# A change to a kernel

A Trainium2 kernel in Tile. Each change is traced through the code before it is run; then its result is given, and at the end why.

## The inputs

From the reference program:

~~~python
kernel_name = 'mk_adj_preln_d2_adj_128_7406d0'
~~~

The reference program's inputs, by name, type and shape:

~~~text
x: float32 [16, 1024, 128]
adj: float32 [16, 1024, 1024]
nodemask: int32 [16, 1024]
L0_gnn_Wq: float32 [128, 128]
L0_gnn_bq: float32 [128]
L0_gnn_Wk: float32 [128, 128]
L0_gnn_bk: float32 [128]
L0_gnn_Wv: float32 [128, 128]
L0_gnn_bv: float32 [128]
L0_gnn_Wo: float32 [128, 128]
L0_gnn_bo: float32 [128]
L1_gnn_Wr1: float32 [128, 128]
L1_gnn_Wx1: float32 [128, 128]
L1_gnn_b1: float32 [128]
L1_gnn_g1: float32 [128]
L1_gnn_be1: float32 [128]
L1_gnn_Wr2: float32 [128, 128]
L1_gnn_Wx2: float32 [128, 128]
L1_gnn_b2: float32 [128]
L1_gnn_g2: float32 [128]
L1_gnn_be2: float32 [128]
L1_gnn_Wr3: float32 [128, 128]
L1_gnn_Wx3: float32 [128, 128]
L1_gnn_b3: float32 [128]
L1_gnn_g3: float32 [128]
L1_gnn_be3: float32 [128]
L1_gnn_Wl: float32 [384, 128]
L1_gnn_bl: float32 [128]
~~~

## The kernel

This version passes the check below. Parts that the changes do not touch are left out, as marked.

~~~python
import math
from contextlib import ExitStack
from functools import partial
import concourse.bass as bass
import concourse.tile as tile
from concourse import mybir
from concourse.masks import make_identity, make_upper_triangular
from concourse._compat import with_exitstack
F32 = mybir.dt.float32
BF = mybir.dt.bfloat16
F16 = mybir.dt.float16
U8 = mybir.dt.uint8
I32 = mybir.dt.int32
# ... lines 14 to 16 left out
PSUM = bass.MemoryType.PSUM
DRAM = bass.MemoryType.DRAM
P = 128
LN_EPS = 1e-5
# ... lines 21 to 27 left out
def swept(ctx: ExitStack, tc: tile.TileContext, t: dict, out: bass.AP, flag: bass.AP):
    nc = tc.nc
    x, adj, nodemask = t["x"], t["adj"], t["nodemask"]
    B, N, D = x.shape
    H = 8
    HD = D // H
    NB = N // P
    HB = NB // 2
    HN = N // 2
    const = ctx.enter_context(tc.tile_pool(name="const", bufs=1))
    dram = ctx.enter_context(tc.tile_pool(name="dram", bufs=1, space=DRAM))
# ... lines 39 to 41 left out
    aT_d = [[dram.tile([P, NB, HN], F32, name=f"aT_d{b}_{c}") for c in range(2)] for b in range(B)]
    ident = const.tile([P, P], F32, name="ident")
    make_identity(nc, ident)
    ident_bf = const.tile([P, P], BF, name="ident_bf")
    nc.vector.tensor_copy(ident_bf, ident)
    ones = const.tile([P, P], F32, name="ones")
    nc.vector.memset(ones, 1.0)
    ln_eps = const.tile([P, 1], F32, name="ln_eps")
    nc.vector.memset(ln_eps, LN_EPS)
    def bcast_vec(where, name):
        v = where.tile([P, D], F32, name=f"bc_{name}")
        nc.sync.dma_start(v, t[name].partition_broadcast(P))
        return v
    def mid(ap, n):
        return ap.unsqueeze(1).to_broadcast([P, n, ap.shape[-1]])
    def last(ap, d):
        return ap.unsqueeze(2).to_broadcast([P, ap.shape[-1], d])
# ... lines 59 to 77 stand in the diff
            ps_tile.rearrange("p k d -> p (k d)"), ones3, pieces.unsqueeze(1).to_broadcast([3, n, D]),
            start=True, stop=False,
        )
    mr_d = [dram.tile([P, NB, N], BF, name=f"mr_d{b}") for b in range(B)]
    kill = const.tile([P, B, NB], F32, name="kill")
    mf = const.tile([P, B * NB], F32, name="mf")
    shared = ctx.enter_context(tc.tile_pool(name="shared", bufs=1))
    def edges(L, b, c, queue, where):
        turn = ((L * B + b) * 2 + c) % 4
        aT = where.tile([P, NB, HN], F32, name=f"aT_{L}_{b}_{c}", tag=f"aT{turn}", bufs=1)
        queue.dma_start(aT, aT_d[b][c])
        mrs = []
        for h in range(2):
            mr = shared.tile([P, HB, HN], BF, name=f"mr_{L}_{b}_{c}_{h}", tag="mr", bufs=4)
            queue.dma_start(mr, mr_d[b][:, h * HB : (h + 1) * HB, c * HN : (c + 1) * HN])
            mrs.append(mr)
        return aT, mrs
    def masks(aT, mrs):
        def piece(h, j):
            part = aT[:, h * HB + j : h * HB + j + 2, :].rearrange("p j n -> p (j n)")
            nc.vector.scalar_tensor_tensor(
                part, mrs[h][:, j : j + 2, :].rearrange("p j n -> p (j n)"), 0.0, part, ALU.is_equal, ALU.mult
            )
        return [partial(piece, h, j) for h in range(2) for j in range(0, HB, 2)]
    mf2 = const.tile([P, B * NB], F32, name="mf2")
    bn_eps = const.tile([P, 1], F32, name="bn_eps")
    nc.vector.memset(bn_eps, BN_EPS)
    norms = const.tile([P, 3, 2], F32, name="norms")
    minus_half = const.tile([P, NB], F32, name="minus_half")
    nc.vector.memset(minus_half, -0.5)
    ps_s = ctx.enter_context(tc.tile_pool(name="ps_s", bufs=2, space=PSUM))
    ps_o = ctx.enter_context(tc.tile_pool(name="ps_o", bufs=1, space=PSUM))
    ps_m = ctx.enter_context(tc.tile_pool(name="ps_m", bufs=1, space=PSUM))
    ps_d = ctx.enter_context(tc.tile_pool(name="ps_d", bufs=1, space=PSUM))
    ahead = {}
    def first_part(p1):
        pool = p1.enter_context(tc.tile_pool(name="p1", bufs=2))
        one = p1.enter_context(tc.tile_pool(name="p1one", bufs=1))
# ... lines 116 to 145 stand in the diff
        own = one.tile([P, 2], F32, name="own")
        nc.vector.tensor_reduce(
            own,
            ident.rearrange("p (j g d) -> p g j d", g=2, d=HD),
            AX.XY,
            ALU.add,
# ... lines 152 to 187 stand in the diff
                        dst[:, j, :], src[:, j, :], AF.Relu, bias=rs[:, 1, j : j + 1], scale=rs[:, 0, j : j + 1]
                    )
        def prepare(b):
# ... lines 191 to 223 stand in the diff
                    nc.tensor.matmul(
                        pv[:, i, :], hT[:, n : n + P], wts["Wv"], start=False, stop=(i == HB - 1)
                    )
                yield "evict"
# ... lines 228 to 240 stand in the diff
                yield from what(1)
            yield "half 0"
            qTs.append(pool.tile([P, 2, HN], F32, name=f"qT_{b}_1", tag="qT"))
            yield True
            yield from query(1)
        def conclude(b, c, acc, xt):
            yield False
            cx = small.tile([P, HB, H, HD], F32, name=f"cx_{b}_{c}", tag="cx", bufs=1)
            oTs = []
            for g in range(2):
                oT = small.tile([P, HN], F32, name=f"oT_{b}_{c}_{g}", tag="oT", bufs=2)
                nc.scalar.copy(oT, acc[g])
                oTs.append(oT)
            for g in range(2):
                yield True
                on = ps_m.tile([P, HB, 4, 32], F32, name=f"on_{b}_{c}_{g}", tag="m")
                for i in range(HB):
                    nc.tensor.transpose(
                        on[:, i, :, :].rearrange("p h d -> p (h d)"), oTs[g][:, i * P : (i + 1) * P], ident
                    )
                yield "evict by VectorE"
                rd = small.tile([P, HB, 4], F32, name=f"rd_{b}_{c}_{g}", tag="rd", bufs=2)
                nc.vector.reciprocal(rd.unsqueeze(3), on[:, :, :, HD : HD + 1])
# ... lines 264 to 284 left out
            part = xt[:, c * HB : (c + 1) * HB, :]
# ... lines 286 to 291 left out
        def begin_sage():
# ... lines 293 to 298 left out
            for i in range(2):
                ys.append(shared.tile([P, NB, D + 1], F32, name=f"y_{i}", tag="xin", bufs=3))
# ... lines 301 to 303 left out
            for what in (incoming_first, given):
                for c in range(2):
                    yield True
                    yield from what(0, 0, c, hT, "y")
        ready = {}
        beside = []
        def take_on(steps, at):
            beside.insert(at, [steps, next(steps)])
        def go_on_with(*kinds):
            for steps in beside[::-1] if kinds == ("first",) else beside:
                if steps[1] in kinds:
                    steps[1] = next(steps[0], None)
                    if steps[1] is None:
                        beside.remove(steps)
                    return
        def attention():
            late = None
            def values(acc, v1, m, g, es, ws):
                for j in range(4):
                    nc.tensor.matmul(
                        acc[g][32 * j : 32 * j + 32, :], v1[:, m, 2 * j + g, :],
                        ws[j // 2][:, j % 2, :], start=(m == 0), stop=False,
                    )
                for j in range(4):
                    nc.tensor.matmul(
# ... lines 329 to 345 stand in the diff
                b, c, m = turns[i]
                a = tiles.pop(i)
                pa = ps_m.tile([P, 512], F32, name=f"pa_{b}_{c}_{m}", tag="m")
                for k in range(HB):
                    nc.tensor.transpose(pa[:, k * P : (k + 1) * P], a[:, k, :], ident)
                yield
                aT = pool.tile([P, 1, HN], F32, name=f"aT_{b}_{c}_{m}", tag="aT", bufs=3)
                nc.scalar.copy(aT[:, 0, :], pa)
                nc.sync.dma_start(aT_d[b][c][:, m, :], aT[:, 0, :])
                nomask = pool.tile([P, 4, HN], BF, name=f"nomask_{b}_{c}_{m}", tag="nomask", bufs=3)
                nc.scalar.activation(
                    nomask[:, 0, :], aT[:, 0, :], AF.Relu, bias=1.0, scale=-1e38, accum_out=zeros[:, i : i + 1]
                )
                for r in range(1, 4):
# ... lines 360 to 375 stand in the diff
                    if c == 0:
                        xt, qTs, kT, v1 = ready.pop(b)
                    acc = [ps_o.tile([P, HN], F32, name=f"acc_{b}_{c}_{g}", tag=f"acc{g}") for g in range(2)]
                    if c == 0 and b + 1 < B:
                        take_on(prepare(b + 1), len(beside))
                    if c == 1 and b + 1 == B:
                        take_on(begin_sage(), len(beside))
                if c == 1 and m == HB + 1:
                    load_x(b + 2)
                load(i + 3)
                aT, nomask = tiles.pop(i)
                for g in range(2):
                    scs = [
                        ps_s.tile([P, 2, HN], F32, name=f"sc_{b}_{c}_{m}_{g}_{q}", tag="sc")
                        for q in range(2)
                    ]
                    for j in range(4):
                        for r in range(4):
                            rows, to = slice(32 * r, 32 * r + 32), 32 * ((r + j) % 4)
# ... lines 395 to 398 left out
                    for j in range(4):
                        rows = slice(32 * j, 32 * j + 32)
                        nc.tensor.matmul(
                            scs[j // 2][:, j % 2, :], kT[rows, mm], qTs[c][rows, g, :],
                            start=False, stop=True, tile_position=(32 * j, 0),
                        )
                    go_on_with(f"half {c}")
                    if g == 0:
                        go_on_with("first")
                        turning = turn_over(i + 2)
                        next(turning, None)
                    else:
# ... lines 411 to 416 stand in the diff
                        nc.scalar.activation(e, scs[q], AF.Exp, scale=1.0 / math.sqrt(HD))
                        es.append(e)
                    go_on_with("evict by VectorE")
                    for q in range(2):
                        w = pool.tile([P, 2, HN], F32, name=f"w_{b}_{c}_{m}_{g}_{q}", tag="w", bufs=4)
                        nc.vector.tensor_tensor(w, es[q], aT.to_broadcast([P, 2, HN]), ALU.mult)
                        ws.append(w)
                    late = (acc, v1, m, g, es, ws)
                    if m == 0 and g == 0 and i > 0:
                        take_on(conclude(*done), 1 if c == 0 else 0)
                        go_on_with(False)
                    go_on_with("evict")
                    if g == 0:
                        next(turning, None)
                    go_on_with(False)
                    yield
                done = (b, c, acc, xt)
            values(*late)
            assert not beside
            ready["last"] = conclude(*done)
        upto = one.tile([P, P], BF, name="upto")
        make_upper_triangular(nc, upto, 1.0, diag=True)
        beyond = one.tile([P, P], BF, name="beyond")
        make_upper_triangular(nc, beyond, 1.0, diag=False)
        one_bf = one.tile([P, 1], BF, name="one_bf")
        nc.vector.memset(one_bf, 1.0)
        changed = one.tile([P, NB * B], F32, name="changed")
        MAGIC = 1.5 * 2.0**23
        def each(ap):
            return ap.unsqueeze(1).to_broadcast([P, B, P])
        def each_half(ap):
            return ap.unsqueeze(1).to_broadcast([P, B // 2, P])
        def dilation():
            rks = [shared.tile([P, B // 2, N + 2], BF, name=f"rk{i}", tag=f"aT{i}") for i in range(2)]
            for rk in rks:
                nc.gpsimd.memset(rk[:, :, 0:2], 0)
            def rk(b, lo, hi):
                return rks[b // (B // 2)][:, b % (B // 2), lo:hi]
            blocks = {}
            def open_block(k):
                left = small.tile([P, B], F32, name=f"left_{k}", tag="left", bufs=2)
                right = signs[:, k, 1, :]
                if k == 0:
                    nc.vector.memset(left, 0.0)
                if k == NB - 1:
# ... lines 462 to 473 stand in the diff
                if n1 < N:
                    nc.scalar.activation(
                        rk(b, 2 + n1, N + 2), ad[:, n1:], AF.Sign, accum_out=blocks[k][1][:, b : b + 1]
                    )
            def fetch_removed(k, b):
                if k > 0:
                    gl = shared.tile([P, N], BF, name=f"gl_{k}_{b}", tag="gl", bufs=2)
                    nc.sync.dma_start(gl[:, : k * P], mr_d[b][:, k, : k * P])
                    blocks[k][3][b] = gl
            def survive(k, b):
                if k > 0:
                    part = rk(b, 2, 2 + k * P)
                    nc.vector.scalar_tensor_tensor(
                        part, part, 0.0, blocks[k][3].pop(b)[:, : k * P], ALU.add, ALU.is_gt,
                        accum_out=blocks[k][0][:, b : b + 1],
                    )
            def last_two(k):
                for b in (B - 2, B - 1):
# ... lines 492 to 500 stand in the diff
                n0 = k * P
                n1 = n0 + P
                left, right = blocks[k][:2]
                dgs = [rks[i][:, :, 2 + n0 : 2 + n1] for i in range(2)]
                halves = [slice(0, B // 2), slice(B // 2, B)]
                up = shared.tile([P, B, P], BF, name=f"up_{k}", tag="mr", bufs=4)
                go_on = shared.tile([P, B, P], BF, name=f"go_on_{k}", tag="mr", bufs=4)
                nc.gpsimd.memset(go_on, 1.0)
                nc.gpsimd.memset(go_on[:, :, 0:1], 0.0)
                for dg, hb in zip(dgs, halves):
                    nc.vector.tensor_tensor(up[:, hb, :], dg, each_half(upto), ALU.mult)
                next(late, None)
                yield 1.3, 1
                w = shared.tile([P, B, P], F16, name=f"w_{k}", tag="mr", bufs=4)
                pd = None
                for hb in halves:
# ... lines 517 to 522 left out
                    next(late, None)
# ... lines 524 to 526 left out
                valid = shared.tile([P, B, P], BF, name=f"valid_{k}", tag="mr", bufs=4)
                cs = small.tile([P, 6, B], F32, name=f"cs_{k}", tag="cs", bufs=2)
                total, most, half, onw, last1, prev = (cs[:, i, :] for i in range(6))
# ... lines 530 to 555 left out
                final = shared.tile([P, B, P], BF, name=f"final_{k}", tag="mr", bufs=4)
# ... lines 557 to 560 left out
                hit = shared.tile([P, B, P], BF, name=f"hit_{k}", tag="mr", bufs=4)
# ... lines 562 to 567 left out
                for r in range(ROUNDS):
# ... lines 569 to 573 left out
                    else:
                        if r - 1 in full:
                            rest = gone[:, B : 2 * B]
# ... lines 577 to 687 left out
        def beside_attention():
# ... lines 689 to 693 left out
            for i, _ in enumerate(attention()):
# ... lines 695 to 704 left out
                if i + 2 >= n_att:
                    pieces = masks(*ahead[0])
# ... lines 707 to 711 left out
        def judge():
# ... lines 713 to 733 left out
    def bank(name, tag):
        where, tag = banks[tag]
        return where.tile([P, 512], F32, name=name, tag=tag)
    places = [("Wr1", "Wx1", "Wr2", "Wx2"), ("Wr3", "Wx3", "Wl0", "Wl1"), ("Wl2", "bl")]
    wts = {}
    def load_weights(i):
        w4 = shared.tile([P, 4, D], F32, name=f"weights_{i}", tag="gl" if i < 2 else "gm", bufs=2)
        for j, name in enumerate(places[i]):
            wts[name] = w4[:, j, :]
            if name == "bl":
                nc.gpsimd.dma_start(wts[name], t["L1_gnn_bl"].partition_broadcast(P))
            elif name[:2] == "Wl":
                l = int(name[2])
                nc.gpsimd.dma_start(wts[name], t["L1_gnn_Wl"][l * P : (l + 1) * P, :])
            else:
                nc.gpsimd.dma_start(wts[name], t[f"L1_gnn_{name}"])
    ys = []
    def sums_so_far(L, b):
        if L == 2:
            return outs[b // 4][:, b % 4]
        prev = shared.tile([P, NB, D], F32, name=f"acc_{L}_{b}", tag="s", bufs=2)
        nc.gpsimd.dma_start(prev, x1_d[b] if L == 0 else acc_d[0][b])
        return prev
    def add_bias(b, prev):
# ... lines 758 to 766 stand in the diff
            n = (c * HB + i) * P
            nc.tensor.matmul(py[:, i, :], hT[:, n : n + P], wts[f"Wl{L}"], start=True, stop=True)
        yield
        k0 = c * HB
        n = HB // 2 if L == 2 and c == 1 else HB
        for i in range(n):
            k = k0 + i
            nc.vector.scalar_tensor_tensor(
                prev[:, k, :], py[:, i, :], mf2[:, b * NB + k : b * NB + k + 1], prev[:, k, :],
                ALU.mult, ALU.add,
            )
        if n < HB:
            tmp = late["pool"].tile([P, HB, D], F32, name=f"tmp_{b}", tag="mine")
            for i in range(n, HB):
                k = b * NB + k0 + i
                nc.scalar.mul(tmp[:, i, :], py[:, i, :], mf2[:, k : k + 1])
            nc.vector.tensor_tensor(prev[:, k0 + n :, :], prev[:, k0 + n :, :], tmp[:, n:, :], ALU.add)
        if L == 2:
            nc.sync.dma_start(
                out[b, c * HN : (c + 1) * HN].rearrange("(k p) d -> p k d", p=P), prev[:, k0 : k0 + HB, :]
            )
        elif c == 1:
            nc.gpsimd.dma_start(acc_d[L][b], prev)
    def whole(steps):
        for _ in steps:
# ... lines 792 to 797 left out
    def incoming_first(L, b, c, hT, tag="n"):
        pt = bank(f"ht_{b}_{c}", tag)
# ... lines 800 to 809 left out
    def given(L, b, c, hT, tag="n"):
# ... lines 811 to 816 left out
    def nodes(L, b, c, hT, aT):
        y = ys[b % 2]
        k0 = b * NB + c * HB
        width = D + 1 if L == 0 else D
        own = bank(f"own_{L}_{b}_{c}", "o").rearrange("p (k d) -> p k d", d=D)
# ... lines 822 to 826 left out
        def evict():
# ... lines 828 to 869 left out
        pt = bank(f"pt_{L}_{b}_{c}", "t")
# ... lines 871 to 874 left out
        nc.vector.bn_stats(late["stats"][:, 2 * b + c, :], pt)
        yield "end"
    turns = [(L, b, c) for L in range(3) for b in range(B) for c in range(2)]
    def fetch(i):
        if i < len(turns) and i not in ahead:
            ahead[i] = edges(*turns[i], nc.sync, shared if i % 4 < 3 else late["pool"])
    def go(steps, *names):
        for name in names:
            assert next(steps) == name
    late = {}
    hTs = []
    def move_in():
        late["pool"] = ctx.enter_context(tc.tile_pool(name="p2", bufs=2))
        fetch(3)
        for b in range(B):
            hTs.append(late["pool"].tile([P, N], F32, name=f"hT{b}", bufs=1))
        late["small"] = ctx.enter_context(tc.tile_pool(name="p2small", bufs=3))
        load_weights(2)
        for i in range(3):
            nc.gpsimd.dma_start(norms[:, i, 0:1], t[f"L1_gnn_g{i + 1}"].rearrange("(d o) -> d o", o=1))
            nc.gpsimd.dma_start(norms[:, i, 1:2], t[f"L1_gnn_be{i + 1}"].rearrange("(d o) -> d o", o=1))
        late["rdeg"] = late["small"].tile([P, B * NB], F32, name="rdeg", bufs=1)
# ... lines 897 to 907 stand in the diff
        for L in range(3):
            if L > 0:
                new_stats(L)
                hT = shared.tile([P, N], F32, name=f"h_{L}_0", tag="ad", bufs=2)
                for c in range(2):
                    incoming(L, 0, c, hT, affine)
                for c in range(2):
                    whole(given(L, 0, c, hT))
            before = None
            for b in range(B):
                more = b + 1 < B
                if more:
                    hTn = shared.tile([P, N], F32, name=f"h_{L}_{b + 1}", tag="ad", bufs=2)
                prev = sums_so_far(L - 1, b) if L > 0 else None
                for c in range(2):
                    i = (L * B + b) * 2 + c
                    for n in range(i, i + 4 if late else i + 3):
                        fetch(n)
                    beside = [nothing] * 3
                    if c == 0 and more:
                        beside[0] = partial(incoming, L, b + 1, 0, hTn, affine)
                        beside[1] = partial(incoming, L, b + 1, 1, hTn, affine)
                        beside[2] = lambda: whole(given(L, b + 1, 0, hTn))
                    if c == 1 and more:
                        beside[0] = lambda: whole(given(L, b + 1, 1, hTn))
                    parts = []
                    if c == 1 and L > 0:
                        parts = [output_part(L - 1, b, h, hT, prev, "y" if more or h == 0 else "o") for h in range(2)]
# ... lines 936 to 941 stand in the diff
                    this = nodes(L, b, c, hT, ahead.pop(i)[0])
                    go(this, "own")
                    if before:
                        go(before, "scaled")
                    beside[0]()
                    if i < 4:
                        next(last_rows, None)
                    go(this, "sums")
                    if i < 4:
# ... lines 951 to 956 stand in the diff
                    pieces[1]()
                    if before:
                        go(before, "result")
                    beside[1]()
                    go(this, "sums")
                    if i < 4:
# ... lines 963 to 968 stand in the diff
                    pieces[3]()
                    if before:
                        go(before, "end")
                    go(this, "sums")
                    if i < 4:
                        next(last_rows, None)
# ... lines 975 to 982 stand in the diff
                        judge()
                        p1.close()
                        move_in()
                        new_stats(0)
                        go(this, "mine")
                    before = this
                if L == 0:
                    fetch_h0(b + 2)
                if more:
                    hT = hTn
            go(before, "scaled", "norm", "result", "transposed", "end")
            for part in parts:
                next(part)
            mv = late["small"].tile([P, 2], F32, name=f"mv{L}", tag="mv", bufs=2)
            nc.vector.bn_aggr(mv, late["stats"])
            affine = late["small"].tile([P, 2], F32, name=f"affine{L}", tag="affine", bufs=2)
            nc.scalar.activation(mv[:, 1:2], mv[:, 1:2], AF.Sqrt, bias=bn_eps)
            nc.vector.reciprocal(mv[:, 1:2], mv[:, 1:2])
            nc.vector.tensor_tensor(affine[:, 0:1], norms[:, L, 0:1], mv[:, 1:2], ALU.mult)
            nc.vector.tensor_tensor(mv[:, 0:1], mv[:, 0:1], affine[:, 0:1], ALU.mult)
            nc.vector.tensor_tensor(affine[:, 1:2], norms[:, L, 1:2], mv[:, 0:1], ALU.subtract)
            for part in parts:
# ... lines 1005 to 1014 left out
                hs[b] = shared.tile([P, N], F32, name=f"h_3_{b}", tag="ad", bufs=2)
# ... lines 1016 to 1019 left out
        for b in range(B):
            hT = hs.pop(b)
            prev = sums_so_far(2, b)
# ... lines 1023 to 1031 left out
def walked(ctx: ExitStack, tc: tile.TileContext, t: dict, out: bass.AP):
    nc = tc.nc
    x, adj, nodemask = t["x"], t["adj"], t["nodemask"]
    B, N, D = x.shape
    H = 8
    HD = D // H
    NB = N // P
    HB = NB // 2
    HN = N // 2
    NTRI = tri(NB)
    const = ctx.enter_context(tc.tile_pool(name="g_const", bufs=1))
# ... lines 1043 to 1047 left out
    ident = const.tile([P, P], F32, name="ident")
# ... lines 1049 to 1066 left out
    kill = const.tile([B, N], BF, name="kill")
    mf = const.tile([P, B * NB], F32, name="mf")
    with ExitStack() as p1:
        pool = p1.enter_context(tc.tile_pool(name="g_p1", bufs=2))
        one = p1.enter_context(tc.tile_pool(name="g_p1one", bufs=1))
        small = p1.enter_context(tc.tile_pool(name="g_p1small", bufs=4))
        ps_s = p1.enter_context(tc.tile_pool(name="g_ps_s", bufs=2, space=PSUM))
        ps_t = p1.enter_context(tc.tile_pool(name="g_ps_t", bufs=1, space=PSUM))
        ps_o = p1.enter_context(tc.tile_pool(name="g_ps_o", bufs=1, space=PSUM))
        ps_m = p1.enter_context(tc.tile_pool(name="g_ps_m", bufs=1, space=PSUM))
# ... lines 1077 to 1079 left out
        nr_i = small.tile([B * NB, P], I32, name="nr_i", bufs=1)
        nc.sync.dma_start(nr_i, nodemask.rearrange("b (k p) -> (b k) p", p=P))
        nr_f = small.tile([B * NB, P], F32, name="nr_f", bufs=1)
        nc.vector.tensor_copy(nr_f, nr_i)
        mps = ps_m.tile([P, 512], F32, name="mps", tag="m")
        nc.tensor.transpose(mps[:, : B * NB], nr_f, ident[: B * NB, : B * NB])
        nc.vector.tensor_copy(mf, mps[:, : B * NB])
        wts = {}
        for name in ("Wq", "Wk", "Wv", "Wo"):
            raw = small.tile([P, D], F32, name=f"raw_{name}", tag="cx", bufs=2)
            nc.sync.dma_start(raw, t[f"L0_gnn_{name}"])
            wps = ps_m.tile([P, 512], F32, name=f"wps_{name}", tag="m")
            nc.tensor.transpose(wps[:, :D], raw, ident)
            wts[name] = one.tile([P, D], F32, name=name)
            nc.vector.tensor_copy(wts[name], wps[:, :D])
        bq = one.tile([P, 1], F32, name="bq")
# ... lines 1096 to 1098 left out
        own = one.tile([P, H], F32, name="own")
# ... lines 1100 to 1102 left out
        v1 = one.tile([P, NB, H, 32], F32, name="v1")
        nc.vector.memset(v1, 0.0)
        nc.vector.memset(v1[:, :, :, HD : HD + 1], 1.0)
        def layer_norm_relu(dst, src, name):
            st = small.tile([P, 3, NB], F32, name=f"st_{name}", tag="lnst", bufs=2)
            nc.vector.tensor_reduce(st[:, 0, :], src, AX.X, ALU.add)
            nc.vector.tensor_scalar(st[:, 0, :], st[:, 0, :], 1.0 / D, None, ALU.mult)
            nc.vector.tensor_tensor(dst, src, last(st[:, 0, :], D), ALU.subtract)
            sq = pool.tile([P, NB, D], F32, name=f"sq_{name}", tag="s", bufs=3)
            nc.gpsimd.tensor_tensor(sq, dst, dst, ALU.mult)
            nc.vector.tensor_reduce(st[:, 1, :], sq, AX.X, ALU.add)
            nc.scalar.activation(st[:, 2, :], st[:, 1, :], AF.Sqrt, bias=ln_eps, scale=1.0 / D)
            nc.vector.reciprocal(st[:, 1, :], st[:, 2, :])
            nc.vector.scalar_tensor_tensor(
                dst, dst, 0.0, last(st[:, 1, :], D), ALU.max, ALU.mult
            )
        def attention():
            for b in range(B):
                xt = pool.tile([P, NB, D], F32, name=f"xt_{b}", tag="xin")
# ... lines 1122 to 1126 left out
                for c in range(2):
                    pt = ps_m.tile([P, 512], F32, name=f"pt_{b}_{c}", tag="m")
# ... lines 1129 to 1132 left out
                qT = one.tile([P, N], F32, name=f"qT_{b}", tag="qT")
                kT = one.tile([P, N], F32, name=f"kT_{b}", tag="kT")
                for dst, w, v in ((qT, wts["Wq"], bq), (kT, wts["Wk"], bk)):
                    for c in range(2):
                        pq = ps_m.tile([P, 512], F32, name=f"pq_{b}_{c}", tag="m")
# ... lines 1138 to 1144 left out
                for c in range(2):
                    pv = ps_m.tile([P, 512], F32, name=f"pv_{b}_{c}", tag="m")
# ... lines 1147 to 1159 left out
                for k in range(NB):
                    at = pool.tile([P, N], F32, name=f"at_{b}_{k}", tag="at")
# ... lines 1162 to 1170 left out
                    for hh in range(H):
# ... lines 1172 to 1190 left out
                        pt = ps_t.tile([P, NB, P], F32, name=f"pw_{b}_{k}_{hh}", tag="pw")
# ... lines 1192 to 1228 left out
        def dilation():
            dg = one.tile([B, P, P + 2], U8, name="dg")
            nc.vector.memset(dg, 0)
            for k in range(NB):
                n0 = k * P
                n1 = n0 + P
                rk = one.tile([P, B, N + 1], U8, name=f"rk_{k}", tag="rk")
# ... lines 1236 to 1239 left out
                for b in range(B):
                    ad = pool.tile([P, N], F32, name=f"ad_{k}_{b}", tag="rows", bufs=3)
# ... lines 1242 to 1250 left out
                    if n1 < N:
                        nc.vector.tensor_scalar(
                            rk[:, b, 1 + n1 :], ad[:, n1:], 0.0, None, ALU.is_gt, ALU.add,
                            accum_out=cnt[:, 1, b : b + 1],
# ... lines 1255 to 1328 left out
        for i, _ in enumerate(attention()):
# ... lines 1330 to 1332 left out
        for _ in todo:
            pass
    const = ctx.enter_context(tc.tile_pool(name="g_const2", bufs=1))
    wts = {}
    for name in ("Wr1", "Wx1", "Wr2", "Wx2", "Wr3", "Wx3"):
        wts[name] = const.tile([P, D], F32, name=name)
# ... lines 1339 to 1348 left out
    mf2 = const.tile([P, B * NB], F32, name="mf2")
    nc.vector.tensor_tensor(mf2, mf, mf, ALU.mult)
    pool = ctx.enter_context(tc.tile_pool(name="g_p2", bufs=2))
    small = ctx.enter_context(tc.tile_pool(name="g_p2small", bufs=3))
    ps = ctx.enter_context(tc.tile_pool(name="g_p2ps", bufs=1, space=PSUM))
    hs = [None] * B
    def dilated(b, c):
        aT = pool.tile([P, NB, HN], F32, name=f"aT0_{b}_{c}", tag="aT", bufs=3)
        for i in range(c * HB, (c + 1) * HB):
            ad = pool.tile([P, N], F32, name=f"adj_{b}_{i}", tag="ad", bufs=3)
            nc.sync.dma_start(ad, adj[b, i * P : (i + 1) * P, :])
            n1 = (i + 1) * P
# ... lines 1361 to 1375 left out
            pt = ps.tile([P, NB, P], F32, name=f"pt_{b}_{i}", tag="t")
# ... lines 1377 to 1382 left out
    def transposed(h, name):
        hT = pool.tile([P, N], F32, name=f"hT_{name}", tag="hT")
        for c in range(2):
            pt = ps.tile([P, 512], F32, name=f"phT_{name}_{c}", tag="m")
# ... lines 1387 to 1390 left out
    def output_part(L, b, hT):
        prev = pool.tile([P, NB, D], F32, name=f"acc_{L}_{b}", tag="acc")
        nc.sync.dma_start(prev, x1_d[b] if L == 0 else acc_d[L - 1][b])
        cols = slice(b * NB, (b + 1) * NB)
        if L == 0:
            tb = pool.tile([P, NB, D], F32, name=f"tb_{b}", tag="h0in")
            nc.gpsimd.tensor_tensor(tb, mid(bl_bc, NB), last(mf[:, cols], D), ALU.mult)
            nc.gpsimd.tensor_tensor(prev, prev, tb, ALU.add)
        for c in range(2):
# ... lines 1400 to 1404 left out
            k0 = b * NB + c * HB
            nc.vector.tensor_tensor(yt, py, last(mf2[:, k0 : k0 + HB], D), ALU.mult)
            part = prev[:, c * HB : (c + 1) * HB, :]
# ... lines 1408 to 1419 left out
    for L in range(3):
        wr, wx, bias = wts[f"Wr{L + 1}"], wts[f"Wx{L + 1}"], vec[f"b{L + 1}"]
        psum_m = ps.tile([P, HB * D], F32, name=f"psum_m{L}", tag="stat")
        for b in range(B):
# ... lines 1424 to 1454 left out
            for c in range(2):
# ... lines 1456 to 1461 left out
                k0 = b * NB + c * HB
# ... lines 1463 to 1534 left out
~~~

## The check

Each version is built for the chip and then run in the instruction-level simulator with its race detector on. The run must end, and the outputs must be finite and agree with the reference within bounds. A version can fail by a data race, a semaphore race, a deadlock, NaN or inf, wrong values, a read of memory that it has not written, or a refusal by the build. The simulator fills memory that was never written with NaN and refuses most reads of bytes that still belong to an earlier tile. Tile gives a tile its slot at its first write; tiles of one tag take their slots in the order in which the code first writes them, while other ready work may be reordered; a deadlock over slots is found when the kernel is built.

## Change 1, to the kernel above

~~~diff
--- before.py
+++ after.py
@@ -59,19 +59,21 @@
     ones3 = const.tile([3, P], BF, name="ones3")
     nc.vector.memset(ones3, 1.0)
     names = ["L0_gnn_bv", "L0_gnn_bo"] + [f"L1_gnn_b{i + 1}" for i in range(3)]
-    n = len(names)
-    bias3 = const.tile([3, n, D], BF, name="bias3")
-    with tc.tile_pool(name="setup", bufs=1) as where:
-        vecs = where.tile([1, 2, n, D], F32, name="vecs")
+    bias3 = const.tile([3, len(names), D], BF, name="bias3")
+    def biases():
+        n = len(names)
+        vecs = [shared.tile([1, n, D], F32, name=f"vecs{i}", tag="mr", bufs=4) for i in range(2)]
         for i, name in enumerate(names):
-            nc.sync.dma_start(vecs[:, 0, i, :], t[name].rearrange("(o d) -> o d", o=1))
-        pieces = where.tile([1, 3, n, D], BF, name="pieces")
+            nc.gpsimd.dma_start(vecs[0][:, i, :], t[name].rearrange("(o d) -> o d", o=1))
+        yield
+        pieces = shared.tile([1, 3, n, D], BF, name="pieces", tag="mr", bufs=4)
         for i in range(3):
-            nc.vector.tensor_copy(pieces[:, i], vecs[:, i % 2])
+            nc.vector.tensor_copy(pieces[:, i], vecs[i % 2])
             if i < 2:
-                nc.vector.tensor_tensor(vecs[:, 1 - i], vecs[:, i], pieces[:, i], ALU.subtract)
+                nc.vector.tensor_tensor(vecs[1 - i], vecs[i], pieces[:, i], ALU.subtract)
         for i in range(3):
-            nc.sync.dma_start(bias3[i : i + 1], pieces[:, i])
+            nc.gpsimd.dma_start(bias3[i : i + 1], pieces[:, i])
+        yield
     def start_with(ps_tile, pieces):
         n = ps_tile.shape[1]
         nc.tensor.matmul(
@@ -116,30 +118,30 @@
         small = p1.enter_context(tc.tile_pool(name="p1small", bufs=4))
         xts = {}
         def load_x(b):
-            if b < B:
+            if b < B and b not in xts:
                 xts[b] = shared.tile([P, NB, D], F32, name=f"xt_{b}", tag="xin", bufs=3)
                 nc.sync.dma_start(xts[b], x[b].rearrange("(k p) d -> p k d", p=P))
+        turns = [(b, c, m) for b in range(B) for c in range(2) for m in range(NB)]
+        tiles = {}
+        def load(i, queue=nc.sync):
+            if i >= len(turns):
+                return
+            b, c, m = turns[i]
+            a = pool.tile([P, HB, P], F32, name=f"a_{b}_{c}_{m}", tag="a", bufs=3)
+            queue.dma_start(
+                a, adj[b, c * HN : (c + 1) * HN, m * P : (m + 1) * P].rearrange("(k p) m -> p k m", p=P)
+            )
+            tiles[i] = a
         load_x(0)
-        nr_i = pool.tile([B * NB, P], I32, name="nr_i", tag="qT")
-        nc.sync.dma_start(nr_i, nodemask.rearrange("b (k p) -> (b k) p", p=P))
-        nr_f = pool.tile([B * NB, P], F32, name="nr_f", tag="qT")
-        nc.vector.tensor_copy(nr_f, nr_i)
-        mps = ps_m.tile([P, 512], F32, name="mps", tag="m")
-        nc.tensor.transpose(mps[:, : B * NB], nr_f, ident[: B * NB, : B * NB])
-        nc.vector.tensor_copy(mf, mps[:, : B * NB])
-        nc.vector.tensor_tensor(mf2, mf, mf, ALU.mult)
-        nc.vector.tensor_scalar(
-            kill.rearrange("p b k -> p (b k)"), mf, 0.0, -1e5, ALU.is_equal, ALU.mult
-        )
+        for i in range(3):
+            load(i, nc.scalar)
+        bias_pieces = biases()
+        next(bias_pieces)
         names = ("Wk", "Wv", "Wq", "Wo")
         raw = pool.tile([P, 4, D], F32, name="raw", tag="kT")
         for i, name in enumerate(names):
             nc.sync.dma_start(raw[:, i, :], t[f"L0_gnn_{name}"])
-        wps = ps_m.tile([P, 4, D], F32, name="wps", tag="m")
-        for i in range(4):
-            nc.tensor.transpose(wps[:, i, :], raw[:, i, :], ident)
         attn_w = one.tile([P, 4, D], F32, name="attn_w")
-        nc.vector.tensor_copy(attn_w, wps)
         wts = {name: attn_w[:, i, :] for i, name in enumerate(names)}
         bk = one.tile([P, 1], F32, name="bk")
         nc.sync.dma_start(bk, t["L0_gnn_bk"].rearrange("(d o) -> d o", o=1))
@@ -152,36 +154,58 @@
         )
         bq = one.tile([P, 3], F32, name="bq")
         nc.sync.dma_start(bq[:, 2:3], t["L0_gnn_bq"].rearrange("(d o) -> d o", o=1))
-        nc.vector.tensor_tensor(bq[:, 0:2], own, bq[:, 2:3].to_broadcast([P, 2]), ALU.mult)
+        nr_i = pool.tile([B * NB, P], I32, name="nr_i", tag="qT")
+        nc.sync.dma_start(nr_i, nodemask.rearrange("b (k p) -> (b k) p", p=P))
+        def turn_weights():
+            wps = ps_d.tile([P, 4, D], F32, name="wps", tag="d")
+            for i in range(4):
+                nc.tensor.transpose(wps[:, i, :], raw[:, i, :], ident)
+            yield
+            nc.vector.tensor_copy(attn_w, wps)
+            nc.vector.tensor_tensor(bq[:, 0:2], own, bq[:, 2:3].to_broadcast([P, 2]), ALU.mult)
+            yield
+        def node_masks():
+            nr_f = pool.tile([B * NB, P], F32, name="nr_f", tag="w", bufs=4)
+            nc.vector.tensor_copy(nr_f, nr_i)
+            mps = ps_d.tile([P, 512], F32, name="mps", tag="d")
+            nc.tensor.transpose(mps[:, : B * NB], nr_f, ident[: B * NB, : B * NB])
+            nc.vector.tensor_copy(mf, mps[:, : B * NB])
+            nc.vector.tensor_tensor(mf2, mf, mf, ALU.mult)
+            nc.vector.tensor_scalar(
+                kill.rearrange("p b k -> p (b k)"), mf, 0.0, -1e5, ALU.is_equal, ALU.mult
+            )
         v1_both = shared.tile([P, 2, NB, H, 32], F32, name="v1_both", tag="aT2")
         v1s = [v1_both[:, i] for i in range(2)]
         for v1 in v1s:
-            nc.gpsimd.memset(v1, 0.0)
-            nc.gpsimd.memset(v1[:, :, :, HD : HD + 1], 1.0)
+            nc.vector.memset(v1[:, :, :, HD:], 0.0)
+            nc.vector.memset(v1[:, :, :, HD : HD + 1], 1.0)
         never = one.tile([P, P], BF, name="never")
         nc.vector.tensor_scalar(never, ident, -BIG, None, ALU.mult)
         signs = one.tile([P, NB, 2, B], F32, name="signs")
         zeros = one.tile([P, B * 2 * NB], F32, name="zeros")
+        nothing = one.tile([P, 1], F32, name="nothing")
+        nc.vector.memset(nothing, 0.0)
         eps8 = one.tile([P, 32], F32, name="eps8")
         nc.vector.memset(eps8, 0.0)
         nc.vector.memset(eps8[:, HD : HD + 1], 1e-8)
         rden = one.tile([P, B * 2, HB, H], BF, name="rden")
-        def layer_norm_relu(dst, src, name):
-            st = shared.tile([P, NB, 6], F32, name=f"st_{name}", tag="lnst", bufs=2)
-            mv = shared.tile([P, NB, 2], F32, name=f"mv_{name}", tag="lnmv", bufs=2)
-            for i in range(0, NB, 2):
+        def layer_norm_relu(dst, src, name, lo=0, hi=NB):
+            st = shared.tile([P, NB, 6], F32, name=f"st_{name}_{lo}", tag="lnst", bufs=2)
+            mv = shared.tile([P, NB, 2], F32, name=f"mv_{name}_{lo}", tag="lnmv", bufs=2)
+            for i in range(lo, hi, 2):
                 for j in range(i, i + 2):
                     nc.vector.bn_stats(st[:, j, :], src[:, j, :])
                 for j in range(i, i + 2):
                     nc.vector.bn_aggr(mv[:, j, :], st[:, j, :])
-                if i + 2 < NB:
+                if i + 2 < hi:
                     yield False
-            rs = shared.tile([P, 2, NB], F32, name=f"rs_{name}", tag="lnrs", bufs=2)
-            nc.vector.tensor_scalar(rs[:, 1, :], mv[:, :, 1], LN_EPS, None, ALU.add)
-            nc.gpsimd.tensor_tensor(rs[:, 0, :], rs[:, 1, :], minus_half, ALU.pow)
+            rs = shared.tile([P, 2, NB], F32, name=f"rs_{name}_{lo}", tag="lnrs", bufs=2)
+            n = slice(lo, hi)
+            nc.vector.tensor_scalar(rs[:, 1, n], mv[:, n, 1], LN_EPS, None, ALU.add)
+            nc.gpsimd.tensor_tensor(rs[:, 0, n], rs[:, 1, n], minus_half[:, n], ALU.pow)
             yield False
-            nc.vector.scalar_tensor_tensor(rs[:, 1, :], mv[:, :, 0], -1.0, rs[:, 0, :], ALU.mult, ALU.mult)
-            for i in range(0, NB, 2):
+            nc.vector.scalar_tensor_tensor(rs[:, 1, n], mv[:, n, 0], -1.0, rs[:, 0, n], ALU.mult, ALU.mult)
+            for i in range(lo, hi, 2):
                 yield "first"
                 for j in range(i, i + 2):
                     nc.scalar.activation(
@@ -191,33 +215,31 @@
             yield False
             xt = xts.pop(b)
             h = shared.tile([P, NB, D], F32, name=f"h_{b}", tag="s", bufs=2)
-            yield from layer_norm_relu(h, xt, f"a{b}")
             hT = shared.tile([P, N], F32, name=f"hT_{b}", tag="s", bufs=2)
-            for c in range(2):
-                yield True
-                pt = ps_m.tile([P, 512], F32, name=f"pt_{b}_{c}", tag="m")
+            def turned(c, bank=(ps_m, "m")):
+                pt = bank[0].tile([P, 512], F32, name=f"pt_{b}_{c}", tag=bank[1])
                 for i in range(HB):
                     nc.tensor.transpose(pt[:, i * P : (i + 1) * P], h[:, c * HB + i, :], ident)
                 yield "evict"
                 nc.scalar.copy(hT[:, c * HN : (c + 1) * HN], pt[:, :HN])
             kT = pool.tile([P, N], F32, name=f"kT_{b}", tag="kT")
-            def query(c):
-                pq = ps_m.tile([P, 512], F32, name=f"pq_{b}_{c}", tag="m")
+            def query(c, bank=(ps_m, "m")):
+                pq = bank[0].tile([P, 512], F32, name=f"pq_{b}_{c}", tag=bank[1])
                 nc.tensor.matmul(pq, wts["Wq"], hT[:, c * HN : (c + 1) * HN], start=True, stop=True)
                 yield "evict"
                 for g in range(2):
                     nc.scalar.activation(
                         qTs[c][:, g, :], pq, AF.Identity, bias=bq[:, g : g + 1], scale=own[:, g : g + 1]
                     )
-            def key(c):
+            def key(c, bank=(ps_m, "m")):
                 cc = slice(c * HN, (c + 1) * HN)
-                pk = ps_m.tile([P, 512], F32, name=f"pk_{b}_{c}", tag="m")
+                pk = bank[0].tile([P, 512], F32, name=f"pk_{b}_{c}", tag=bank[1])
                 nc.tensor.matmul(pk, wts["Wk"], hT[:, cc], start=True, stop=True)
                 yield "evict"
                 nc.scalar.activation(kT[:, cc], pk, AF.Identity, bias=bk)
             v1 = v1s[b % 2]
-            def value(c):
-                pv = ps_m.tile([P, HB, D], F32, name=f"pv_{b}_{c}", tag="m")
+            def value(c, bank=(ps_m, "m")):
+                pv = bank[0].tile([P, HB, D], F32, name=f"pv_{b}_{c}", tag=bank[1])
                 start_with(pv, bias3[:, 0, :])
                 for i in range(HB):
                     n = (c * HB + i) * P
@@ -228,13 +250,40 @@
                 nc.scalar.copy(
                     v1[:, c * HB : (c + 1) * HB, :, :HD], pv.rearrange("p k (h d) -> p k h d", d=HD)
                 )
-            for what in (key, value):
+            if b == 0:
+                first = layer_norm_relu(h, xt, "a0", 0, HB)
+                for _ in range(2):
+                    next(first)
+                yield "weights"
+                yield from first
+                yield "weights"
+                yield from turned(0)
+                yield "turn 1"
+                second = layer_norm_relu(h, xt, "a0", HB, NB)
+                for _ in range(2):
+                    next(second)
+                yield from key(0)
+                qTs = [pool.tile([P, 2, HN], F32, name=f"qT_{b}_0", tag="qT")]
+                yield from query(0, (ps_d, "d"))
+                yield "biases"
+                yield from second
+                ready[b] = (xt, qTs, kT, v1)
                 yield True
-                yield from what(0)
-            yield "half 1"
-            qTs = [pool.tile([P, 2, HN], F32, name=f"qT_{b}_0", tag="qT")]
-            yield True
-            yield from query(0)
+                yield from value(0, (ps_d, "d"))
+                yield True
+                yield from turned(1)
+            else:
+                yield from layer_norm_relu(h, xt, f"a{b}")
+                for c in range(2):
+                    yield True
+                    yield from turned(c)
+                for what in (key, value):
+                    yield True
+                    yield from what(0)
+                yield "half 1"
+                qTs = [pool.tile([P, 2, HN], F32, name=f"qT_{b}_0", tag="qT")]
+                yield True
+                yield from query(0)
             ready[b] = (xt, qTs, kT, v1)
             for what in (key, value):
                 yield True
@@ -329,17 +378,6 @@
                         acc[g][32 * j : 32 * j + 32, :], eps8,
                         es[j // 2][:, j % 2, :], start=False, stop=(m == NB - 1),
                     )
-            turns = [(b, c, m) for b in range(B) for c in range(2) for m in range(NB)]
-            tiles = {}
-            def load(i):
-                if i >= len(turns):
-                    return
-                b, c, m = turns[i]
-                a = pool.tile([P, HB, P], F32, name=f"a_{b}_{c}_{m}", tag="a", bufs=3)
-                nc.sync.dma_start(
-                    a, adj[b, c * HN : (c + 1) * HN, m * P : (m + 1) * P].rearrange("(k p) m -> p k m", p=P)
-                )
-                tiles[i] = a
             def turn_over(i):
                 if i >= len(turns):
                     return
@@ -360,16 +398,24 @@
                     nc.sync.dma_start(nomask[: P - 32 * r, r, :], nomask[32 * r :, 0, :])
                     nc.sync.dma_start(nomask[P - 32 * r :, r, :], nomask[: 32 * r, 0, :])
                 tiles[i] = (aT, nomask)
-            for i in range(3):
-                load(i)
+            first_turns = [turn_over(i) for i in range(2)]
+            weights = turn_weights()
+            next(first_turns[0])
+            next(first_turns[0], None)
+            rest = prepare(0)
+            for step in rest:
+                if step == "weights":
+                    next(weights)
+                elif step == "turn 1":
+                    for _ in first_turns[1]:
+                        pass
+                elif step == "biases":
+                    next(bias_pieces)
+                elif 0 in ready:
+                    beside.append([rest, step])
+                    break
             load_x(1)
             load_x(2)
-            for i in range(2):
-                for _ in turn_over(i):
-                    pass
-            take_on(prepare(0), 0)
-            while 0 not in ready:
-                go_on_with(True, False, "evict", "first", "half 1")
             for i, (b, c, m) in enumerate(turns):
                 mm = slice(m * P, (m + 1) * P)
                 if m == 0:
@@ -411,6 +457,9 @@
                         go_on_with(True)
                     if late:
                         values(*late)
+                    elif g == 0:
+                        node_masks()
+                        go_on_with(True)
                     es, ws = [], []
                     for q in range(2):
                         e = pool.tile([P, 2, HN], F32, name=f"e_{b}_{c}_{m}_{g}_{q}", tag="e", bufs=4)
@@ -462,12 +511,26 @@
                     nc.vector.memset(right, 0.0)
                 blocks[k] = (left, right, {}, {})
             def fetch(k, b):
+                if k == 0:
+                    blocks[0][2][b] = shared.tile([P, N], F32, name=f"ad_0_{b}", tag="mr", bufs=4)
+                    nc.gpsimd.dma_start(blocks[0][2][b], adj[b, :P, :])
+                    return
                 ad = shared.tile([P, N], F32, name=f"ad_{k}_{b}", tag="ad", bufs=2)
                 nc.sync.dma_start(ad, adj[b, k * P : (k + 1) * P, :])
                 blocks[k][2][b] = ad
             def read(k, b):
                 ad = blocks[k][2].pop(b)
                 n1 = (k + 1) * P
+                if k == 0 and b % 2:
+                    for part, of, count in (
+                        (rk(b, 2, 2 + n1), ad[:, :n1], signs[:, k, 0, b : b + 1]),
+                        (rk(b, 2 + n1, N + 2), ad[:, n1:], blocks[k][1][:, b : b + 1]),
+                    ):
+                        nc.vector.scalar_tensor_tensor(
+                            part, of, 0.0, nothing.to_broadcast([P, of.shape[-1]]), ALU.add, ALU.not_equal,
+                            accum_out=count,
+                        )
+                    return
                 nc.scalar.activation(
                     rk(b, 2, 2 + n1), ad[:, :n1], AF.Sign, accum_out=signs[:, k, 0, b : b + 1]
                 )
@@ -492,9 +555,12 @@
                     survive(k, b)
                     yield
             open_block(0)
+            for b in range(4):
+                fetch(0, b)
             for b in range(B):
-                fetch(0, b)
                 read(0, b)
+                if b + 4 < B:
+                    fetch(0, b + 4)
                 yield 0.3, b % 2
             late = iter(())
             for k in range(NB):
@@ -758,9 +824,12 @@
         if b == 0:
             late["tb"] = shared.tile([P, NB, D], F32, name="tb", tag="xin", bufs=3)
         tb = late["tb"]
-        for k in range(NB):
-            nc.scalar.mul(tb[:, k, :], wts["bl"], mf[:, b * NB + k : b * NB + k + 1])
+        for k0 in (0, HB):
+            for k in range(k0, k0 + HB):
+                nc.scalar.mul(tb[:, k, :], wts["bl"], mf[:, b * NB + k : b * NB + k + 1])
+            yield
         nc.vector.tensor_tensor(prev, prev, tb, ALU.add)
+        yield
     def output_part(L, b, c, hT, prev, tag):
         py = bank(f"py_{L}_{b}_{c}", tag).rearrange("p (k d) -> p k d", d=D)
         for i in range(HB):
@@ -897,11 +966,11 @@
     def new_stats(L):
         late["stats"] = late["small"].tile([P, 2 * B, 6], F32, name=f"stats{L}", tag="stats", bufs=2)
     p1 = ctx.enter_context(ExitStack())
-    attend, judge = first_part(p1)
     affine = None
     with tc.manual_schedule(
         engines={mybir.EngineType.PE, mybir.EngineType.Activation, mybir.EngineType.DVE}
     ):
+        attend, judge = first_part(p1)
         hT, last_rows = attend()
         next(last_rows)
         nothing = lambda: None
@@ -936,6 +1005,7 @@
                         if more:
                             beside[1] = partial(whole, parts[0])
                             beside[2] = partial(whole, parts[1])
+                    biased = add_bias(b, prev) if c == 0 and L == 1 else None
                     pieces = masks(*ahead[i + 1]) if i + 1 < len(turns) else [nothing] * 4
                     if i == 0:
                         next(last_rows)
@@ -951,6 +1021,8 @@
                         next(last_rows, None)
                         if i == 0:
                             next(last_rows)
+                    if biased:
+                        next(biased)
                     pieces[0]()
                     if before:
                         go(before, "norm")
@@ -963,6 +1035,8 @@
                         next(last_rows, None)
                         if i == 0:
                             next(last_rows)
+                    if biased:
+                        next(biased)
                     if before:
                         go(before, "transposed")
                     pieces[2]()
@@ -975,8 +1049,8 @@
                         if i == 0:
                             next(last_rows)
                     beside[2]()
-                    if c == 0 and L == 1:
-                        add_bias(b, prev)
+                    if biased:
+                        next(biased)
                     go(this, "sums")
                     if i == 0:
                         next(last_rows)
~~~

### Trace

1. Hunks in order.
 - Bias setup becomes the generator `biases()`. `vecs0`, `vecs1` and `pieces` move to `shared` tag `mr` (4 slots), with DMAs on gpsimd.
 - `load`, `turns` and `tiles` move up; the first three `a` loads go on the scalar queue. `nr_i` moves after `raw`.
 - `turn_weights` and `node_masks` appear, with PSUM in `ps_d` tag `d` and `nr_f` in tag `w`. The `v1` memsets narrow to columns `HD:` on VectorE, and `nothing` is new.
 - `layer_norm_relu` gets `lo, hi`. `prepare(0)` gets its own order, with some banks in `ps_d`.
 - The attention prologue is rewritten; `node_masks()` runs at turn 0.
 - `fetch(0, b)` uses tag `mr`; `read(0, b)` for odd b goes to VectorE.
 - `add_bias` becomes a generator; `first_part` moves inside `manual_schedule`.

2. Do the bias pieces keep their values? The first `next` makes five DMAs into `vecs[0]`, filling it. The second copies piece 0 from `vecs[0]`, writes `vecs[1] = vecs[0] - p0`, copies piece 1 from `vecs[1]`, writes `vecs[0] = vecs[1] - p1`, and copies piece 2. Every read follows its write. `len(names)` resolves to the outer list of 5, because `names` inside `first_part` is a separate local. `shared` is bound before `first_part` is called. Sizes are taken at N=1024 and D=128, which fit `HD = D // H` and the one-bank tiles `[P, HN]`. `vecs` is 5·128·4 = 2560 bytes and `pieces` is 3·5·128·2 = 3840 bytes, against an `mr` slot of 4·512·2 = 4096. `ad_0_b` is 1024·4 = 4096. The slots do not grow, and the `setup` pool disappears.

3. Are `mr` slots free for the four `ad_0_b` tiles? `vecs0`, `pieces` and `vecs1` hold three. Their last readers (a VectorE copy, a VectorE subtract and the `bias3` DMAs) are issued at the "biases" step, before attention's first yield. The loop then reads b before fetching b+4: fetch 0..3, read 0, fetch 4, read 1, fetch 5. Each new tile waits only for a reader already written. `up_0` and later tiles come after all reads. No cycle over slots appears.

4. Does the prologue step through its generators correctly? `prepare(0)` yields False. `first` over blocks 0..3 gives False after pair 0, then the second `next` runs pair 2 and the power and gives False. "weights" transposes into `wps`. The two "first" steps apply Relu to h blocks 0..3. The second "weights" evacuates `wps` and makes `bq[:, 0:2]`. `turned(0)` follows, then "turn 1", two steps of `second`, `key(0)`, `query(0)` in `d`, "biases", the rest of `second`, `ready[0]`, and `yield True`, where the loop breaks. `weights` is advanced twice and has two yields; `bias_pieces` is advanced twice in all and has two. No StopIteration arises.

5. Under program order on PE, ACT and DVE, can a one-buffer PSUM tag wait on an evacuation emitted later? Tag `m`: pa_0 is copied out at the second `next`, pt_0_0 at "evict", pa_1 by exhausting its generator, pk_0_0 at "evict". Tag `d`: `wps` is copied before pq_0_0 is written, pq_0_0 is read by two activations, then `mps`, then pv_0_0. Turn 0, g=0: pa_2 sits in `m` until the last `next(turning)`, while `mps` and pv_0_0 use `d`. `mps` is read into `mf` before pv_0_0's first matmul in code order. At g=1 `turned(1)` takes `m` after pa_2 was copied. The order is sound.

6. Does `value(0)` land before `values` reads v1? `late` is None only at turn 0, g=0. There `node_masks()` runs, `go_on_with(True)` issues value(0)'s matmuls, and `go_on_with("evict")` copies them into v1. The first `values` call is at g=1, later. `start_with` reads `bias3`, whose DMAs were issued at "biases".

7. Are later halves on time? The True steps fall at g=1: `turned(1)` at turn 0, `key(1)` at turn 1, `value(1)` at turn 2; "half 0" and `query(1)` come at turn 3. kT's second half is first read at m=4, and `qTs[1]` at turn 8. Both come after their writers. The second assignment `ready[0] = ...` leaves a stale dictionary entry that no printed line pops, so it has no machine effect.

8. Tags `qT`, `kT`, `s`. `nr_i` holds one `qT` slot until `node_masks`; qT_0_0 takes the other; qT_0_1 at turn 3 comes after nr_i's reader. `raw` is read by the `wps` transposes before kT_1 needs its slot. h_1 is first written at turn 3's "first", after `turned(1)` of h_0 at turn 0. hT_1 follows `query(1)` at turn 3. `nr_f` precedes the first w.

9. Is any v1 byte unwritten? Columns 16..31 come from the memsets and columns 0..15 from `value(0)` and `value(1)` per half. A block is read only after its half is evicted, so the narrower memset leaves no gap. NaN suspicion closed.

10. Are `mf`, `mf2` and `kill` written before use? They are written at turn 0, g=0, before attention's first yield. The printed first stage of dilation does not use them, and `conclude` starts at turn 8. Lines 689 to 693 are left out, so dilation work placed ahead of attention cannot be excluded there.

11. Does the VectorE `read` match the Sign form? `(of + 0.0) != 0` gives 1 wherever Sign of a positive entry gives 1, with fp32 counts in the same columns. For a nonnegative adjacency the values agree; a negative entry would differ, though Sign would then put -1 in the reach map as well. `nothing` is `[P, 1]`, memset to 0, broadcast along the row, all in SBUF from partition 0, so the two-quadrant hazard that the Trainium skill describes for VectorE does not arise. `accum_out` has the same form as in `survive`.

12. `load_x(2)`: the guard skips the repeat at b=0, c=1, because xts[2] is popped only by prepare(2), taken on at b=1. xt_3 takes xt_0's slot after conclude(0, 1), which starts at b=1's first turn. Three `xin` slots suffice.

13. `add_bias`: three yields and three `next(biased)` calls, all outside the `i < 4` branches. The tensor add comes at the third, before the c=1 turn that runs `output_part` on `prev`. `tb` for b+1 is rewritten by ScalarE after VectorE's add for b in code order.

14. Half-range normalisation: `mv[:, n, 1]`, `rs[:, :, n]` and `minus_half[:, n]` have width 4, and only blocks filled by the same call are read. `rs[:, 0, j]` for j in lo..hi is written. Two slots serve the two calls.

15. Nothing traced fails. The riskiest new access is `values` at turn 0, g=1 reading v1 and `bias3`-derived sums, closed by the `elif g == 0` branch followed by `go_on_with("evict")`. What remains is unseen lines and the builder's handling of the wider manual schedule. The forecast is a pass.

Verdict before the run: it passes the check (chance of passing: 77 in 100).

### Result

The version passed the check.

## Why change 1 passed

A near version deadlocked:

~~~text
DeadlockException: Deadlock detected!
Tile ad_1_2_2903 (needed by I-2904, InstDMACopy from kernel.py::519) is waiting for a slot of tag 'ad' of pool 'shared' (bufs=2); all of that tag's slots are held by ad_1_0_2660, ad_1_1_2772.
Tile xt_3_4099 (needed by I-4100, InstDMACopy from kernel.py::123) is waiting for a slot of tag 'xin' of pool 'shared' (bufs=3); all of that tag's slots are held by xt_0_224, xt_1_382, xt_2_384.
Tile pv_0_0_424 (needed by I-425, InstMatmult from kernel.py::79) is waiting for a slot of tag 'm' of pool 'ps_m' (bufs=1); all of that tag's slots are held by pa_0_0_2_412.
[cut]
~~~

From that version to this one:

~~~diff
--- before.py
+++ after.py
@@ -270,5 +270,5 @@
                 ready[b] = (xt, qTs, kT, v1)
                 yield True
-                yield from value(0)
+                yield from value(0, (ps_d, "d"))
                 yield True
                 yield from turned(1)
~~~

The tightest place is turn 0, g=0. There `turn_over(2)` has put `pa_0_0_2` in the only slot of `ps_m` tag `m` by `next(turning, None)`. Its reader, `nc.scalar.copy(aT[:, 0, :], pa)`, is written only at the second `next(turning, None)`, after `go_on_with("evict")`. In between, `elif g == 0:` runs `node_masks()` and `go_on_with(True)`, which issues the matmuls of `value(0)`.

The passing line `yield from value(0, (ps_d, "d"))` puts `pv_0_0` in the other pool, where `mps` is already read by `nc.vector.tensor_copy(mf, mps[:, : B * NB])`.

With plain `value(0)`, `pv_0_0` asks for tag `m`. The message names that pair: `pv_0_0_424` waits while `pa_0_0_2_412` holds the slot. The engines PE, Activation and DVE are under `manual_schedule`, so the copy that would free `pa` stands after the copy of `pv_0_0` on ScalarE, and that copy needs the matmuls that wait. The waits on `ad` and `xin` are likely consequences; the message does not give their order.

The deciding rule, a one-slot tag whose release is written later in a fixed order, comes from the code and the message.

On a chip. No chip run of this version is shown, and a pass in the simulator leaves that open.

The trace in hindsight. The forecast was right. Step 5 decided it: it names `pa_2` sitting in `m` "until the last `next(turning)`" while `mps` and `pv_0_0` use `d`, the very pair in the message. Its order of writer and reader holds for each bank it lists.



The pass settles step 10's doubt about dilation work in left-out lines and step 15's about the wider manual schedule, for this build and simulator only. Step 11's equality of Sign and not-equal holds on the condition of a nonnegative adjacency, which no printed line shows; for these inputs the outputs agreed with the reference within the check's bounds. Step 15 named reading v1 as the riskiest access; the near run shows the bank of `pv_0_0` was the tighter place, though step 5 had closed it.

To carry over. When work is interleaved by generators under a fixed engine order, check for each new tile of a one-buffer PSUM tag that the previous holder's reader is already written before the new tile's first write.
